# A change to a kernel

A Trainium2 kernel in raw Bass. Each change is traced through the code before it is run; then its result is given, and at the end why.

## The inputs

From the reference program:

~~~python
kernel_name = 'mk_recurrent_d2_jaxref_r4_c12e85'
~~~

The reference program's inputs, by name, type and shape:

~~~text
L0_attn_x: float32 [8, 512, 256]
L0_attn_Wq: float32 [256, 256]
L0_attn_Wk: float32 [256, 256]
L0_attn_Wv: float32 [256, 256]
L0_attn_norm_w: float32 [8, 32]
L0_attn_Wo: float32 [256, 256]
L0_attn_bo: float32 [256]
L0_attn_diff_weight: float32 []
L0_ffn_w_route: float32 [8, 256]
L0_ffn_compress: float32 [16, 256]
L0_ffn_routed: float32 [8, 256, 16]
L1_attn_W_in: float32 [3072, 256]
L1_attn_b_in: float32 [3072]
L1_attn_k_dist_emb: float32 [11, 64]
L1_attn_v_dist_emb: float32 [11, 64]
L1_attn_W_out: float32 [256, 1024]
L1_attn_b_out: float32 [256]
L1_ffn_theta: float32 [256, 256]
L1_ffn_phi: float32 [256, 256]
L1_ffn_theta_noise: float32 [256, 256]
L1_ffn_phi_noise: float32 [256, 256]
~~~

## The kernel

This version passes the check below. Parts that the changes do not touch are left out, as marked.

~~~python
from contextlib import ExitStack
import numpy as np
import concourse.bass as bass
from concourse import mybir
F32 = mybir.dt.float32
F32R = mybir.dt.float32r
I32 = mybir.dt.int32
ALU = mybir.AluOpType
ACT = mybir.ActivationFunctionType
X = mybir.AxisListType.X
P = 128
B, S, E = 8, 512, 256
KC = E // P
# ... lines 14 to 21 left out
NE, R = 8, 16
WCAT = E + NE + R
STACK = 4 * F0
MROW = 96
MROWS = 2 * HG
# ... lines 27 to 34 left out
H1 = 16
D1 = 64
HP = H1 // 2
NREL = 8
NS = 64
NT1 = S // NS
TOK = NS * B
TT = TOK // P
BLK = 32
# ... lines 44 to 47 left out
def wait(eng, sem, value):
    if not (isinstance(value, int) and value <= 0):
        eng.wait_ge(sem, value)
def stand_alone(eng, passed):
    eng.sem_inc(passed, 1)
def over_batches(eng, body, before=1):
# ... lines 54 to 86 left out
def layer0(nc, io, x1_dram):
    with ExitStack() as ctx:
        def sb(name, shape, dt=F32):
            return ctx.enter_context(nc.sbuf_tensor(name, shape, dt))
        def bank(name):
# ... lines 92 to 94 left out
        ident = sb("ident0", [P, P])
# ... lines 96 to 109 left out
        xn = sb("xn", [P, QT, E])
        xt = sb("xt", [P, KC, S])
        xt_h, xt_l = sb("xt_h", [P, KC, S], F32R), sb("xt_l", [P, KC, S], F32R)
# ... lines 113 to 131 left out
        ot = sb("ot", [P, KC, S])
# ... lines 133 to 136 left out
        xr, x1o = sb("xr", [P, QT, E]), sb("x1o", [P, 2, E])
# ... lines 138 to 141 left out
        misc = bank("misc0")
# ... lines 143 to 152 left out
        m.xt_psum = sem("xt_psum0")
        m.xt_high = sem("xt_high0")
        m.xt_low = sem("xt_low0")
# ... lines 156 to 159 left out
        m.parked = sem("parked0")
        m.stacked = sem("stacked0")
        m.v_psum = sem("v_psum0")
        m.vnew_ok = sem("vnew_ok0")
        m.v_ok = sem("v_ok0")
# ... lines 165 to 205 left out
        m.sg_ok = sem("sg_ok0")
# ... lines 207 to 299 left out
        def _(pe):
# ... lines 301 to 304 left out
            def job(kind, i, k):
                if kind == "XT":
                    pe.wait_ge(m.xn_ok, QT * (i + 1))
                    for t in range(QT):
                        mm = pe.transpose(misc[:, t * P:(t + 1) * P], xn[:, t, k * P:(k + 1) * P], ident[:, :])
                    mm.then_inc(m.xt_psum, 1)
                if kind == "PROJ":
                    hf = k
                    n = 0
                    for kc in range(KC):
                        for w, x in ((wqk_h, xt_h), (wqk_h, xt_l), (wqk_l, xt_h)):
                            mm = pe.matmul(misc[:, :], w[:, kc, hf, :], x[:, kc, :], start=(n == 0), stop=(n == 5))
                            n += 1
                    mm.then_inc(m.proj_psum, 1)
                if kind == "V":
                    if k == 0:
                        pe.wait_ge(m.xt_sum, i + 1)
                    for kc in range(KC):
                        mm = pe.matmul(misc[:, 0:WCAT], xt[:, kc, k * P:(k + 1) * P], wcat[:, kc, :],
                                       start=(kc == 0), stop=(kc == KC - 1))
                    mm.then_inc(m.v_psum, 1)
                if kind == "M":
                    pe.wait_ge(m.m_low, i + 1)
                    for c in range(QT):
                        mm = pe.matmul(misc[MROW:MROW + MROWS, c * P:(c + 1) * P],
# ... lines 330 to 332 left out
                if kind == "TD":
                    pe.wait_ge(m.d_evac, i + 1)
                    for t in range(QT):
                        mm = pe.transpose(misc[:, t * P:(t + 1) * P], dt_[:, t * P:(t + 1) * P], ident[:, :])
                    mm.then_inc(m.td_psum, 1)
                if kind == "TA":
                    pe.wait_ge(m.a_evac, HALF * (i + 1))
                    for hf in range(HALF):
                        mm = pe.transpose(misc[:, hf * P:(hf + 1) * P], at[:, hf, k * P:(k + 1) * P], ident[:, :])
                    mm.then_inc(m.ta_psum, 1)
                if kind == "OT":
                    pe.wait_ge(m.o_ok, QT * (i + 1))
                    for t in range(QT):
                        mm = pe.transpose(misc[:, t * P:(t + 1) * P], o[:, t, k * P:(k + 1) * P], ident[:, :])
                    mm.then_inc(m.ot_psum, 1)
                if kind == "ZT":
                    pe.wait_ge(m.z_ok, i + 1)
                    for t in range(QT):
                        mm = pe.transpose(misc[:, t * P:(t + 1) * P], z[:, t, :, :].rearrange("p e r -> p (e r)"),
# ... lines 352 to 373 left out
            def value_step(b, hf, c):
# ... lines 375 to 381 left out
                for h in range(HG):
                    mm = pe.matmul(a_bank[BLK * h:BLK * h + BLK, :],
# ... lines 384 to 386 left out
            def denominators(b, d):
# ... lines 388 to 391 left out
                for h in range(HG):
                    mm = pe.matmul(d_bank[BLK * h:BLK * h + BLK, :], pick[:, hf, :], sums[:, buf, h, :],
# ... lines 394 to 396 left out
            def side(kind, i, k):
# ... lines 398 to 407 left out
            def body(b):
                nonlocal prev
                last = isinstance(b, int) and b >= B - 1
# ... lines 411 to 442 left out
        def _(act):
# ... lines 444 to 456 left out
            def side(kind, i, k):
# ... lines 458 to 535 left out
        def _(dve):
# ... lines 537 to 569 left out
            for kc in range(KC):
                dve.tensor_scalar(wo[:, kc, :], wo[:, kc, :], normw[:, kc:kc + 1], one_dw[:, 0:1], ALU.mult,
                                  ALU.mult).then_inc(m.fold, 1)
            dve.tensor_scalar(bo[:, :], bo[:, :], one_dw[:, 0:1], None, ALU.mult).then_inc(m.fold, 1)
# ... lines 574 to 578 left out
            def side(kind, i, k):
                if kind == "XT":
                    dve.wait_ge(m.xt_high, KC * i + k + 1)
                    dve.tensor_tensor(xt_l[:, k, :], misc[:, :], xt_h[:, k, :].bitcast(F32),
                                      ALU.subtract).then_inc(m.xt_low, 1)
                if kind == "PROJ":
                    dve.wait_ge(m.qk_high, i + 1)
                    wait(dve, m.parked, 32 * i)
                    dve.tensor_tensor(qk_l[:, :], misc[:, :], qk_h[:, :].bitcast(F32), ALU.subtract).then_inc(m.qk_low, 1)
                if kind == "MS":
# ... lines 589 to 592 left out
                    dve.tensor_tensor(msplit[:, :, 1, :], negmax[:, k, :, :], msplit[:, :, 0, :].bitcast(F32),
                                      ALU.subtract).then_inc(m.m_low, 1)
                if kind == "VCOPY":
                    dve.wait_ge(m.vnew_ok, QT * (i + 1))
                    wait(dve, m.a_done, 16 * i)
                    dve.tensor_copy(v[:, :, :], vnew[:, :, 0:E]).then_inc(m.v_ok, 1)
# ... lines 599 to 609 left out
                if kind == "TA":
# ... lines 611 to 616 left out
                    dve.tensor_tensor(an[:, :, :, :], misc[:, :].rearrange("p (s h e) -> p s h e", s=HALF, h=HG),
                                      rec[:, k, :, :].unsqueeze(3).to_broadcast([P, HALF, HG, DH0]),
                                      ALU.mult).then_inc(m.an_ok, 1)
                    dve.wait_ge(m.an_ok, QT * i + k + 1)
                    maps = an[:, :, :, :].rearrange("p (g i) h e -> p g i (h e)", g=2)
                    dve.tensor_tensor(o[:, k, :].rearrange("p (g n) -> p g n", g=2), maps[:, :, 0, :],
                                      maps[:, :, 1, :], ALU.add).then_inc(m.o_ok, 1)
                if kind == "WF":
# ... lines 625 to 627 left out
                    dve.scalar_tensor_tensor(s_[:, k, :], misc[:, 0:E], rms[:, k:k + 1], bo[:, :],
                                             op0=ALU.mult, op1=ALU.add).then_inc(m.s_ok, 1)
                    dve.scalar_tensor_tensor(g_[:, k, :], th[:, k, :], 1.0, misc[:, E:2 * E],
                                             op0=ALU.add, op1=ALU.mult).then_inc(m.wf_gate, 1)
# ... lines 632 to 634 left out
            def gate(b):
# ... lines 636 to 640 left out
                for src, top, num, hot in ((lg, 0, 1, 1), (gt[:, 2, :, :], 2, 3, 3)):
# ... lines 642 to 645 left out
                    dve.tensor_tensor(gt[:, 0, :, :], gt[:, 0, :, :], w8, ALU.mult).then_inc(m.gate, 1)
# ... lines 647 to 652 left out
                    if top == 0:
                        dve.scalar_tensor_tensor(gt[:, 2, :, :], gt[:, 1, :, :], -3e38, lg,
                                                 op0=ALU.mult, op1=ALU.add).then_inc(m.gate, 1)
                        dve.wait_ge(m.gate, n + 1)
                        n = n + 1
                dve.tensor_tensor(gs[:, 4, :], gs[:, 2, :], gs[:, 0, :], ALU.subtract).then_inc(m.gate_d, 1)
            def gate_end(b):
                n = GATES * b + 11
                dve.wait_ge(m.gate_e, b + 1)
                dve.tensor_scalar(gs[:, 6, :], gs[:, 5, :], 1.0, None, ALU.add).then_inc(m.gate, 1)
# ... lines 663 to 665 left out
                dve.tensor_tensor(gs[:, 6, :], gs[:, 5, :], gs[:, 7, :], ALU.mult).then_inc(m.gate, 1)
                dve.tensor_tensor(gt[:, 4, :, :], gt[:, 1, :, :], wide(7), ALU.mult).then_inc(m.gate, 1)
                dve.wait_ge(m.gate, n + 4)
                dve.tensor_tensor(gt[:, 5, :, :], gt[:, 3, :, :], wide(6), ALU.mult).then_inc(m.gate, 1)
                dve.wait_ge(m.gate, n + 5)
                dve.tensor_tensor(gt[:, 6, :, :], gt[:, 4, :, :], gt[:, 5, :, :], ALU.add).then_inc(m.gate, 1)
# ... lines 672 to 684 left out
            def body(b):
                first = isinstance(b, int) and b < 1
                last = isinstance(b, int) and b >= B - 1
# ... lines 688 to 716 left out
        def _(pool):
            def rstd_of(b):
                pool.wait_ge(m.aggr, QT * (b + 1))
                wait(pool, m.xn_ok, QT * b)
                stand_alone(pool, m.pool_passed)
                pool.tensor_scalar(veps[:, :], mv[:, :, 1], LN_EPS, None, ALU.add).then_inc(m.veps_ok, 1)
                pool.wait_ge(m.veps_ok, b + 1)
                pool.tensor_tensor(rstd[:, :], veps[:, :], mhalf[:, :], ALU.pow).then_inc(m.rstd_ok, 1)
            def add_chunk(b, hf, c):
# ... lines 726 to 731 left out
                pool.tensor_tensor(sums[:, hf % 2, :, :], before, probs[:, c, :, :], ALU.add).then_inc(m.sum_ok, 1)
            def add_pair(b, c2):
                pool.wait_ge(m.exp_done, UNITS * (HALF * b + 3) + 8 * (c2 + 1))
                pool.wait_ge(m.d_done, len(D_PARTS) * b + 2 + c2)
                pool.tensor_tensor(sums[:, 1 - c2, :, :], probs[:, 2 * c2, :, :], probs[:, 2 * c2 + 1, :, :],
                                   ALU.add).then_inc(m.sum_ok, 1)
            def add_parts(b):
                pool.wait_ge(m.xt_low, KC * (b + 1))
                wait(pool, m.v_psum, QT * b)
                pool.tensor_tensor(xt[:, :, :], xt_h[:, :, :].bitcast(F32), xt_l[:, :, :].bitcast(F32),
                                   ALU.add).then_inc(m.xt_sum, 1)
            def rms_of(b):
# ... lines 744 to 746 left out
                pool.tensor_scalar(ms[:, :], ss[:, :], 1.0 / E, EPS32, ALU.mult, ALU.add).then_inc(m.ms_ok, 1)
                pool.wait_ge(m.ms_ok, b + 1)
                pool.tensor_tensor(rms[:, :], ms[:, :], mhalf[:, :], ALU.pow).then_inc(m.rms_ok, 1)
            def residual(b, k):
                pool.wait_ge(m.wf_gate, QT * b + k + 1)
                pool.tensor_tensor(g_[:, k, :], s_[:, k, :], g_[:, k, :], ALU.mult).then_inc(m.prod_ok, 1)
# ... lines 753 to 756 left out
                pool.tensor_tensor(x1o[:, k % 2, :], xr[:, k, :], g_[:, k, :], ALU.add).then_inc(m.x1_ok, 1)
# ... lines 758 to 761 left out
            def body(b):
                first = isinstance(b, int) and b < 1
                last = isinstance(b, int) and b >= B - 1
# ... lines 765 to 768 left out
                for hf in range(HALF - 1):
                    for c in range(1, 4):
                        add_chunk(b, hf, c)
                        if (hf, c) == (1, 1) and not last:
# ... lines 773 to 785 left out
                residual(B - 1, k)
def layer1_steps():
    steps = [("V", k) for k in range(2 * TT)] + [("Q", 0), ("K", 0)]
    for hp in range(HP):
# ... lines 790 to 800 stand in the diff
def layer1(nc, io, x1_dram, out):
    with ExitStack() as ctx:
        def sb(name, shape, dt=F32):
            return ctx.enter_context(nc.sbuf_tensor(name, shape, dt))
# ... lines 805 to 808 left out
        W3 = 3 * H1 * D1
        win_h, win_l = sb("win_h", [P, KC, W3], F32R), sb("win_l", [P, KC, W3], F32R)
        cs_h, cs_l = sb("cs_h", [P, KC, 2 * E], F32R), sb("cs_l", [P, KC, 2 * E], F32R)
        wout = sb("wout", [P, HP, E])
# ... lines 813 to 819 stand in the diff
        kdx = sb("kdx", [P, 2, NREL])
        mhalf, halfpi = sb("mhalf1", [P, TT]), sb("halfpi", [P, 1])
        work = sb("work", [P, KC * W3])
        v = work[:, 0:TT * H1 * D1].rearrange("p (t n) -> p t n", t=TT)
        rm = work[:, TT * H1 * D1:].rearrange("p (t h k) -> p t h k", t=TT, h=H1)
        xb, xn, xr = sb("xb1", [P, TT, E]), sb("xn1", [P, TT, E]), sb("xr1", [P, TT, E])
        stat, mv = sb("stat1", [P, TT, 6]), sb("mv1", [P, TT, 2])
        veps, rstd = sb("veps1", [P, TT]), sb("rstd1", [P, TT])
        xt = sb("xt1", [P, KC, TOK])
        xt_h, xt_l = sb("xt_h1", [P, KC, TOK], F32R), sb("xt_l1", [P, KC, TOK], F32R)
        qt, kt = sb("qt", [P, 2, TOK]), sb("kt", [P, 2, TOK])
        sc, ex = sb("sc", [P, 2, 2, TT, BLK]), sb("ex", [P, 2, 2, TT, BLK])
        mx, sm, rc = sb("mx", [P, 2, 2, TT]), sb("sm", [P, 2, 2, TT]), sb("rc", [P, 2, 2, TT])
        ec = sb("ec", [P, 2, 2, TT, NREL])
# ... lines 834 to 840 stand in the diff
        q2, th = sb("q2", [P, TT, E]), sb("th1", [P, TT, E])
        so = sb("so", [P, 2, E])
        wqn = ot[:, 0:4, :].rearrange("p a b -> p (a b)").rearrange("p (h c) -> p h c", h=HP)
        vdx = ot[:, 4:6, :].rearrange("p a b -> p (a b)").rearrange("p (h c) -> p h c", h=HP)
        kdb = ot[:, 6, 0:HP * 2 * NREL].rearrange("p (h c) -> p h c", h=HP)
        ones = ot[:, 7, 0:P]
        ang = [t[:, 0:KC, :] for t in (xb, xn)]
        noise = [t[:, 0:KC, :] for t in (q2, th)]
        turns = [xb[:, KC:2 * KC, :], xn[:, KC:2 * KC, :]]
        cs = xr[:, :, :].rearrange("p (k a) n -> p k (a n)", k=KC)
        pr = banks("pr", 2)
        s_ps = banks("s_ps", 2)
        o_ps = banks("o_ps", 2)
        misc = banks("misc1")[:, 0, :]
# ... lines 855 to 876 left out
        m.xt_psum = sem("xt_psum1")
        m.xt_high = sem("xt_high1")
        m.xt_low = sem("xt_low1")
        m.r_psum = sem("r_psum1")
        m.r_evac = sem("r_evac1")
# ... lines 882 to 884 left out
        m.v_psum = sem("v_psum1")
        m.v_ok = sem("v_ok1")
        m.qk_psum = sem("qk_psum1")
        m.qk_ok = sem("qk_ok1")
# ... lines 889 to 896 left out
        m.pc_ok = sem("pc_ok1")
        m.p_ok = sem("p_ok1")
        m.pt_ok = sem("pt_ok1")
        m.o_psum = sem("o_psum1")
        m.ot_ok = sem("ot_ok1")
        m.f_psum = sem("f_psum1")
# ... lines 903 to 907 left out
        m.p15_zero = sem("p15_zero1")
        m.p15_sum = sem("p15_sum1")
        m.pd_ok = sem("pd_ok1")
        m.pd_psum = sem("pd_psum1")
        m.pdt_ok = sem("pdt_ok1")
        m.w_psum = sem("w_psum1")
        m.so_ok = sem("so_ok1")
        m.sg_ok = sem("sg_ok1")
        m.xr_load = sem("xr_load1")
        m.x2_ok = sem("x2_ok1")
# ... lines 918 to 921 left out
        m.pool_passed = sem("pool_passed1")
        m.pe_passed = sem("pe_passed1")
        m.stored = (m.stored_even, m.stored_odd)
# ... lines 925 to 936 stand in the diff
            sp.dma_start(work[:, :].rearrange("p (k n) -> p k n", k=KC),
                         io["win"].rearrange("(k p) n -> p k n", p=P)).then_inc(m.w_load, 16)
            for dst, name in ((ang[0], "theta"), (ang[1], "phi"), (noise[0], "theta_noise"), (noise[1], "phi_noise")):
# ... lines 940 to 947 stand in the diff
            def rows(i):
                return x1_dram.rearrange("n s c -> (n s) c").rearrange("(i t p) c -> i p t c", t=TT, p=P)[i]
            def load_x(i):
# ... lines 951 to 956 left out
            def body(i):
                wait(sp, m.x2_ok, TT * i)
                stand_alone(sp, m.sp_passed)
                sp.dma_start(xr[:, :, :], rows(i)).then_inc(m.xr_load, 16)
                if not (isinstance(i, int) and i >= NT1 - 1):
                    load_x(i + 1)
                o_rows = out.rearrange("n s c -> (n s) c").rearrange("(i t p) c -> i t p c", t=TT, p=P)
# ... lines 964 to 970 stand in the diff
        @block.tensor
        def _(pe):
            pe.wait_ge(m.b_load, 16 * BLOADS)
            for hp in range(HP):
                for kc in range(KC):
                    pe.matmul(misc[:, kc * P + 2 * NREL * hp:kc * P + 2 * NREL * (hp + 1)],
                              wqn[:, hp, kc * P:(kc + 1) * P], kdx[:, :, :].rearrange("p a b -> p (a b)"),
                              start=True, stop=True)
            for hp in range(HP):
                mm = pe.matmul(fin[:, 0:E], vdx[:, hp, :], wout[:, hp, :], start=(hp == 0), stop=(hp == HP - 1))
            pe.wait_ge(m.kdb_ok, HP)
            for hp in range(HP):
                mm = pe.matmul(o_ps[:, 0, 2 * NREL * hp:2 * NREL * (hp + 1)], ones, kdb[:, hp, :],
                               start=True, stop=True)
            mm.then_inc(m.g_psum, 1)
# ... lines 986 to 989 left out
            prev_misc = [None]
            def misc_free():
                if prev_misc[0] is not None:
                    wait(pe, *drained(*prev_misc[0]))
            def three(dst, w_h, w_l, x_h, x_l, inc):
                n = 0
                for kc in range(KC):
                    for a, b in ((w_h, x_h), (w_h, x_l), (w_l, x_h)):
# ... lines 998 to 1011 stand in the diff
                    wait(pe, *drained(through_pr[n - 2][0], i, through_pr[n - 2][1]))
# ... lines 1013 to 1019 stand in the diff
                    prev_misc[0] = ("PD", i - 1, 0)
                misc_free()
                pe.wait_ge(m.xt_low, KC * (i + 1))
                for t in range(TT):
                    for kc in range(KC):
                        mm = pe.matmul(misc[:, t * P:(t + 1) * P], xt[:, kc, t * P:(t + 1) * P],
                                       gk[:, kc, :, :].rearrange("p h r -> p (h r)"), start=(kc == 0), stop=(kc == KC - 1))
                mm.then_inc(m.r_psum, 1)
                prev_misc[0] = ("R", i, 0)
                for kind, k in steps:
                    if kind == "V":
                        t, half = k // 2, k % 2
                        c = 2 * H1 * D1 + 512 * half
                        three(free_pr(i, kind, k),
                              lambda kc: xt_h[:, kc, t * P:(t + 1) * P], lambda kc: xt_l[:, kc, t * P:(t + 1) * P],
                              lambda kc: win_h[:, kc, c:c + 512], lambda kc: win_l[:, kc, c:c + 512], m.v_psum)
                    if kind in ("Q", "K"):
                        c = H1 * D1 * (kind == "K") + P * k
                        three(free_pr(i, kind, k),
                              lambda kc: win_h[:, kc, c:c + P], lambda kc: win_l[:, kc, c:c + P],
# ... lines 1040 to 1044 left out
                    if kind == "S":
                        pe.wait_ge(m.qk_ok, 2 * HP * i + 2 * k + 2)
                        wait(pe, m.sc_ok, HP * i + k)
                        stand_alone(pe, m.pe_passed)
                        for blk in range(NBLK):
                            q, t = blk % 4, blk // 4
                            for h in range(2):
                                mm = pe.matmul(s_ps[BLK * q:BLK * (q + 1), h, BLK * t:BLK * (t + 1)],
                                               qt[D1 * h:D1 * (h + 1), k % 2, BLK * blk:BLK * (blk + 1)],
                                               kt[D1 * h:D1 * (h + 1), k % 2, BLK * blk:BLK * (blk + 1)],
                                               start=True, stop=True)
                        mm.then_inc(m.s_psum, 1)
                    if kind == "AV":
                        pe.wait_ge(m.pt_ok, 4 * (HP * i + k + 1))
                        if k == 0:
                            pe.wait_ge(m.v_ok, 2 * TT * (i + 1))
                            wait(pe, m.so_ok, TT * i)
                        wait(pe, m.ot_ok, HP * i + k - 1)
                        for t in range(TT):
                            for h in range(2):
                                c = D1 * (2 * k + h)
                                mm = pe.matmul(o_ps[D1 * h:D1 * (h + 1), k % 2, P * t:P * (t + 1)],
                                               v[:, t, c:c + D1], pt[k % 2][:, h, t, :], start=True, stop=True)
                        mm.then_inc(m.o_psum, 1)
# ... lines 1069 to 1093 stand in the diff
        @block.scalar
        def _(act):
            act.wait_ge(m.w_load, 16)
            act.activation(win_h[:, :, :].rearrange("p k n -> p (k n)"), work[:, :], ACT.Copy).then_inc(m.w_high, 1)
            act.wait_ge(m.trig, 8)
            act.activation(cs[:, :, 0:E], turns[0], ACT.Sin, scale=-1.0, bias=halfpi[:, 0:1]).then_inc(m.sin_ok, 1)
            act.wait_ge(m.trig, 15)
            act.activation(cs[:, :, E:2 * E], ang[1], ACT.Sin).then_inc(m.sin_ok, 1)
            act.wait_ge(m.sin_ok, 2)
            act.activation(cs_h[:, :, :], cs, ACT.Copy).then_inc(m.cs_high, 1)
            act.wait_ge(m.g_psum, 1)
# ... lines 1105 to 1121 stand in the diff
                act.activation(ex[:, k % 2, :, :, :], sc[:, k % 2, :, :, :], ACT.Exp, scale=D1 ** -0.5).then_inc(m.ex_ok, 1)
# ... lines 1123 to 1128 stand in the diff
                        act.wait_ge(m.qk_psum, n + 1)
# ... lines 1130 to 1136 stand in the diff
                        act.activation(sq[:, k % 2, :], pr[:, through_pr.index((kind, k)) % 2, :],
                                       ACT.Square).then_inc(m.sq_ok, 1)
                    if kind == "S" and k >= 1:
                        exp_pair(i, k - 1)
                    if kind == "AV":
                        if k == HP - 2:
                            exp_pair(i, HP - 1)
# ... lines 1144 to 1157 stand in the diff
        @block.vector
        def _(dve):
            for i in range(2):
                dve.memset(pt[i][:, :, :, :], 0.0).then_inc(m.zero_pt, 1)
            dve.memset(mhalf[:, :], -0.5).then_inc(m.consts_ok, 1)
            dve.memset(halfpi[:, :], float(np.pi / 2)).then_inc(m.consts_ok, 1)
            dve.wait_ge(m.theta_load, 16 * TLOADS)
            dve.wait_ge(m.consts_ok, 2)
            n = 0
            for a in range(2):
                ops = [lambda: dve.tensor_tensor(ang[a], ang[a], noise[a], ALU.add),
                       lambda: dve.tensor_scalar(turns[a], ang[a], float(1 / (2 * np.pi)), ROUND, ALU.mult, ALU.add),
                       lambda: dve.tensor_scalar(turns[a], turns[a], ROUND, None, ALU.subtract)]
                ops += [(lambda c: lambda: dve.scalar_tensor_tensor(ang[a], turns[a], -c, ang[a], op0=ALU.mult, op1=ALU.add))(c)
                        for c in TWO_PI]
                ops += [lambda: dve.tensor_scalar(ang[a], ang[a], PI_BELOW, -PI_BELOW, ALU.min, ALU.max)]
                if a == 0:
                    ops += [lambda: dve.scalar_tensor_tensor(turns[0], ang[0], -1.0, ang[0], op0=ALU.mult, op1=ALU.max)]
                for op in ops:
                    op().then_inc(m.trig, 1)
                    n += 1
                    dve.wait_ge(m.trig, n)
            dve.wait_ge(m.w_high, 1)
            dve.tensor_tensor(win_l[:, :, :].rearrange("p k n -> p (k n)"), work[:, :],
# ... lines 1182 to 1188 stand in the diff
            dve.wait_ge(m.w_low, 1)
            dve.wait_ge(m.g_ok, 3)
            def norm_stats(i):
                dve.wait_ge(m.x_load, 16 * (i + 1))
# ... lines 1193 to 1199 left out
            def normalise(i):
                dve.wait_ge(m.rstd_ok, i + 1)
                wait(dve, m.xt_psum, KC * i)
                for t in range(TT):
# ... lines 1204 to 1214 stand in the diff
                dve.tensor_tensor(r15[:, :, :, NREL - 1:], misc[:, :].rearrange("p (t h r) -> p t h r", t=TT, h=H1),
                                  beta[:, :, :].unsqueeze(1).to_broadcast([P, TT, H1, NREL]), ALU.add).then_inc(m.r_evac, 1)
                dve.wait_ge(m.r_evac, i + 1)
                dve.tensor_copy(r15[:, :, :, 0:NREL - 1], r15[:, :, :, 2 * NREL - 2:NREL - 1:-1]).then_inc(m.r_flip, 1)
            def own_keys(i, s):
                src = r15[:, :, :, NREL - 1 - s:2 * NREL - 1 - s]
                if s == 0:
                    dve.wait_ge(m.r_flip, i + 1)
                    wait(dve, m.rm_ok, TT * i)
                    dve.tensor_scalar(rt[:, :, :, :], src, own[:, 0:1], None, ALU.mult).then_inc(m.r_sum, 1)
                else:
                    dve.wait_ge(m.r_sum, NREL * i + s)
                    dve.scalar_tensor_tensor(rt[:, :, :, :], src, own[:, s:s + 1], rt[:, :, :, :],
                                             op0=ALU.mult, op1=ALU.add).then_inc(m.r_sum, 1)
            def scores(i, k):
# ... lines 1230 to 1235 left out
                dve.tensor_tensor(a, s_ps[:, :, 0:TT * BLK].rearrange("p h (t k) -> p h t k", t=TT),
                                  rm[:, :, 2 * k:2 * k + 2, :].rearrange("p t h k -> p h t k"), ALU.add).then_inc(m.sc_ok, 1)
# ... lines 1238 to 1240 left out
                dve.tensor_tensor(a, a, mx[:, k % 2, :, :].unsqueeze(3).to_broadcast([P, 2, TT, BLK]),
                                  ALU.subtract).then_inc(m.sub_ok, 1)
            def probabilities(i, k):
# ... lines 1244 to 1246 left out
                wait(dve, m.pc_ok, n - 1)
                dve.tensor_reduce(ec[:, k % 2, :, :, :].rearrange("p h t s -> p (h t) s"),
                                  e.rearrange("p h t (n s) -> p (h t) s n", n=4), X, ALU.add).then_inc(m.ec_ok, 1)
                dve.wait_ge(m.ec_ok, n + 1)
                dve.tensor_reduce(sm[:, k % 2, :, :], ec[:, k % 2, :, :, :], X, ALU.add).then_inc(m.sm_ok, 1)
                dve.wait_ge(m.sm_ok, n + 1)
# ... lines 1253 to 1260 stand in the diff
                                  ALU.mult).then_inc(m.p_ok, 1)
                dve.wait_ge(m.p_ok, n + 1)
                wait(dve, m.o_psum, n - 1)
                for q in range(4):
# ... lines 1265 to 1314 stand in the diff
                        probabilities(i, k - 1)
                    if k == 1 and not last:
# ... lines 1317 to 1332 stand in the diff
            pool.wait_ge(m.consts_ok, 2)
            pool.wait_ge(m.x_load, 16)
            def rstd_of(i):
                pool.wait_ge(m.aggr, TT * (i + 1))
                wait(pool, m.xn_ok, i)
                stand_alone(pool, m.pool_passed)
                pool.tensor_scalar(veps[:, :], mv[:, :, 1], LN_EPS, None, ALU.add).then_inc(m.veps_ok, 1)
                pool.wait_ge(m.veps_ok, i + 1)
                pool.tensor_tensor(rstd[:, :], veps[:, :], mhalf[:, :], ALU.pow).then_inc(m.rstd_ok, 1)
            rstd_of(0)
            pool.wait_ge(m.b_load, 16 * BLOADS)
            def body(i):
                last = isinstance(i, int) and i >= NT1 - 1
                pool.wait_ge(m.r_sum, NREL * (i + 1))
                wait(pool, m.sc_ok, HP * i)
                for t in range(TT):
                    pool.tensor_tensor(rm[:, t, :, :].rearrange("p h (n s) -> p h n s", n=4),
# ... lines 1350 to 1362 stand in the diff
    kdx = np.zeros((2, D1, 2, NREL), np.float32)
    vdx = np.zeros((2, D1, HP, H1, NREL), np.float32)
    for h in range(2):
        kdx[h, :, h, :] = kd.T
        for hp in range(HP):
            vdx[h, :, hp, 2 * hp + h, :] = vd.T
    p = np.arange(P)
    key = np.arange(BLK)
# ... lines 1371 to 1378 stand in the diff
        "bout": a["L1_attn_b_out"],
        "theta": a["L1_ffn_theta"], "phi": a["L1_ffn_phi"],
        "theta_noise": a["L1_ffn_theta_noise"], "phi_noise": a["L1_ffn_phi_noise"],
        "apart": np.where((p[:, None] % BLK) // NREL == key[None, :] // NREL, 0.0, NEG).astype(np.float32),
        "own": (p[:, None] % NREL == np.arange(NREL)[None, :]).astype(np.float32),
        "ones": np.ones((P, P), np.float32),
        "ident": np.eye(P, dtype=np.float32),
    }
    return {k: np.ascontiguousarray(v) for k, v in out.items()}
def layout0(a):
    def halves(w):
        return w.reshape(2, HG, 2, F0, E).transpose(4, 0, 2, 1, 3).reshape(E, HALF, HG * F0)
# ... lines 1391 to 1414 left out
def kernel(**inputs):
# ... lines 1416 to 1419 left out
    arrays, io = {}, []
    for layer, layout in enumerate((layout0, layout1)):
        io.append({})
        for k, v in layout(a).items():
            arrays[f"in{layer}_{k}"] = v
            io[-1][k] = nc.dram_tensor(f"in{layer}_{k}", v.shape, mybir.dt.from_np(v.dtype), kind="ExternalInput").ap()
# ... lines 1426 to 1429 left out
~~~

## The check

Each version is built for the chip and then run in the instruction-level simulator with its race detector on. The run must end, and the outputs must be finite and agree with the reference within bounds. A version can fail by a data race, a semaphore race, a deadlock, NaN or inf, wrong values, a read of memory that it has not written, or a refusal by the build. The simulator fills memory that was never written with NaN and refuses most reads of bytes that still belong to an earlier tile. The race detector takes semaphore waits and drains, with what follows from them, as order. Queue order serves between TensorE's matmuls and transposes, except in the row-tile case below; on another engine it does not order a compute instruction's write after an earlier compute instruction's read, whatever the distance. It also counts as data races, when nothing orders them, two engines on one PSUM bank and 32-partition quadrant, reads included; two matmuls from different row tiles of one tiling mode into one bank and quadrant; and two Pool instructions in which different Q7 cores both read or both write the same 16 partitions, the cores being counted from each operand's start partition. A wait on an engine's compute instruction covers its earlier compute instructions. Most reads of SBUF or PSUM bytes last written under another tensor's name are refused, padding included.

## Change 1, to the kernel above

~~~diff
--- before.py
+++ after.py
@@ -790,11 +790,11 @@
         if hp + 1 < HP:
             steps += [("Q", hp + 1), ("K", hp + 1)]
         steps += [("S", hp)]
-        if hp < TT:
-            steps += [("F", hp)]
         if hp >= 2:
             steps += [("AV", hp - 2)]
-    return steps + [("AV", HP - 2), ("AV", HP - 1)]
+    return steps + [("F", 0), ("F", 1), ("AV", HP - 2), ("F", 2), ("F", 3), ("AV", HP - 1)]
+W_ORDER = (1, 2, 0, 3)
+W_DONE = {t: n + 1 for n, t in enumerate(W_ORDER)}
 TWO_PI = (6.28125, 0.0019350051879882812, 3.019916050561733e-07)
 ROUND = 1.5 * 2.0 ** 23
 PI_BELOW = 3.1415925
@@ -813,7 +813,7 @@
         gk = sb("gk", [P, KC, H1, NREL])
         ud = sb("ud", [P, E])
         beta = sb("beta", [P, H1, NREL])
-        bqk, bv, bout = sb("bqk", [P, 2 * HP]), sb("bv", [P, H1 * D1]), sb("bout", [P, E])
+        bqkv, bout = sb("bqkv", [P, 3 * HP]), sb("bout", [P, E])
         ident = sb("ident1", [P, P])
         apart = sb("apart", [P, BLK])
         own = sb("own", [P, NREL])
@@ -834,7 +834,7 @@
         pt = [sb(f"pt{i}", [P, 2, TT, P]) for i in range(2)]
         ot = sb("ot1", [P, HP, TOK])
         r15, rt = sb("r15", [P, TT, H1, 2 * NREL - 1]), sb("rt", [P, TT, H1, NREL])
-        p15, pc = sb("p15", [P, TT, H1, 2 * NREL - 1]), sb("pc", [P, TT, H1, NREL])
+        p15, pc = sb("p15", [P, H1, TT, 2 * NREL - 1]), sb("pc", [P, H1, TT, NREL])
         pd = sb("pd", [P, TT, H1, NREL])
         pdt = sb("pdt", [P, TOK])
         sq = sb("sq", [P, 2, 2 * E])
@@ -925,12 +925,12 @@
         def drained(kind, i, k):
             return {"V": (m.v_ok, 2 * TT * i + k + 1), "Q": (m.qk_ok, 2 * HP * i + 2 * k + 1),
                     "K": (m.qk_ok, 2 * HP * i + 2 * k + 2), "F": (m.sq_ok, TT * i + k + 1),
-                    "W": (m.so_ok, TT * i + k + 1), "R": (m.r_evac, i + 1), "XT": (m.xt_low, KC * i + k + 1),
+                    "W": (m.so_ok, TT * i + W_DONE.get(k, 0)), "R": (m.r_evac, i + 1), "XT": (m.xt_low, KC * i + k + 1),
                     "PD": (m.pdt_ok, i + 1)}[kind]
         steps = layer1_steps()
         through_pr = [x for x in steps if x[0] in "VQKF"] + [("W", 1), ("W", 2)]
         assert len(through_pr) % 2 == 0
-        BLOADS, TLOADS = 11, 4
+        BLOADS, TLOADS = 10, 4
         block = ctx.enter_context(nc.Block())
         @block.sync
         def _(sp):
@@ -940,8 +940,8 @@
                 sp.dma_start(dst, io[name].rearrange("(k p) n -> p k n", p=P)).then_inc(m.theta_load, 16)
             for dst, src in (
                     (wqn, io["wqn"].rearrange("(h p) c -> p h c", p=P)), (vdx, io["vdx"]), (kdx[:, :, :], io["kdx"]),
-                    (wout[:, :, :], io["wout"].rearrange("(h p) c -> p h c", p=P)), (bqk[:, :], io["bqk"]),
-                    (bv[:, :], io["bv"].partition_broadcast(P)), (bout[:, :], io["bout"].partition_broadcast(P)),
+                    (wout[:, :, :], io["wout"].rearrange("(h p) c -> p h c", p=P)), (bqkv[:, :], io["bqkv"]),
+                    (bout[:, :], io["bout"].partition_broadcast(P)),
                     (ident[:, :], io["ident"]), (apart[:, :], io["apart"]), (own[:, :], io["own"]),
                     (ones, io["ones"])):
                 sp.dma_start(dst, src).then_inc(m.b_load, 16)
@@ -964,7 +964,7 @@
                 for t in range(TT):
                     sp.wait_ge(m.x2_ok, TT * i + t + 1)
                     stand_alone(sp, m.sp_passed)
-                    sp.dma_start(o_rows[i, t], so[:, t % 2, :]).then_inc(m.stored[t % 2], 16)
+                    sp.dma_start(o_rows[i, W_ORDER[t]], so[:, t % 2, :]).then_inc(m.stored[t % 2], 16)
             over_batches(sp, body)
             for stored in m.stored:
                 sp.wait_ge(stored, 16 * NT1 * TT // 2)
@@ -998,14 +998,13 @@
                         mm = pe.matmul(dst, a(kc), b(kc), start=(n == 0), stop=(n == 3 * KC - 1))
                         n += 1
                 mm.then_inc(inc, 1)
-            def transposes(i):
+            def transposes(i, kc):
                 pe.wait_ge(m.xn_ok, i + 1)
-                for kc in range(KC):
-                    misc_free()
-                    for t in range(TT):
-                        mm = pe.transpose(misc[:, t * P:(t + 1) * P], xn[:, t, kc * P:(kc + 1) * P], ident[:, :])
-                    mm.then_inc(m.xt_psum, 1)
-                    prev_misc[0] = ("XT", i, kc)
+                misc_free()
+                for t in range(TT):
+                    mm = pe.transpose(misc[:, t * P:(t + 1) * P], xn[:, t, kc * P:(kc + 1) * P], ident[:, :])
+                mm.then_inc(m.xt_psum, 1)
+                prev_misc[0] = ("XT", i, kc)
             def free_pr(i, kind, k):
                 n = through_pr.index((kind, k))
                 if n >= 2:
@@ -1013,7 +1012,8 @@
                 elif not (isinstance(i, int) and i < 1):
                     wait(pe, *drained(through_pr[n - 2][0], i - 1, through_pr[n - 2][1]))
                 return pr[:, n % 2, :]
-            transposes(0)
+            for kc in range(KC):
+                transposes(0, kc)
             def body(i):
                 last = isinstance(i, int) and i >= NT1 - 1
                 if not isinstance(i, int):
@@ -1069,25 +1069,29 @@
                 def w_bank(t):
                     return (fin, pr[:, through_pr.index(("W", 1)) % 2, :], pr[:, through_pr.index(("W", 2)) % 2, :],
                             o_ps[:, 0, :])[t]
-                pe.wait_ge(m.ot_ok, HP * (i + 1))
                 for t in range(TT):
+                    if t < KC and not last:
+                        transposes(i + 1, t)
+                    if t == 3:
+                        pe.wait_ge(m.pd_ok, 2 * (i + 1))
+                        misc_free()
+                        for u in range(TT):
+                            mm = pe.transpose(misc[:, u * P:(u + 1) * P], pd[:, u, :, :].rearrange("p h r -> p (h r)"),
+                                              ident[:, :])
+                        mm.then_inc(m.pd_psum, 1)
+                        prev_misc[0] = ("PD", i, 0)
                     if t == 0:
                         wait(pe, m.so_ok, TT * i)
+                        pe.wait_ge(m.ot_ok, HP * i + HP - 1)
                     if t in (1, 2):
                         free_pr(i, "W", t)
                     for hp in range(HP):
+                        if t == 0 and hp == HP - 1:
+                            pe.wait_ge(m.ot_ok, HP * (i + 1))
                         pe.matmul(w_bank(t)[:, 0:E], ot[:, hp, t * P:(t + 1) * P], wout[:, hp, :],
                                   start=(hp == 0), stop=False)
-                if not last:
-                    transposes(i + 1)
-                pe.wait_ge(m.pd_ok, 2 * (i + 1))
-                misc_free()
-                for t in range(TT):
-                    mm = pe.transpose(misc[:, t * P:(t + 1) * P], pd[:, t, :, :].rearrange("p h r -> p (h r)"), ident[:, :])
-                mm.then_inc(m.pd_psum, 1)
-                prev_misc[0] = ("PD", i, 0)
                 pe.wait_ge(m.pdt_ok, i + 1)
-                for t in range(TT):
+                for t in W_ORDER:
                     pe.matmul(w_bank(t)[:, 0:E], pdt[:, t * P:(t + 1) * P], ud[:, :],
                               start=False, stop=True).then_inc(m.w_psum, 1)
             over_batches(pe, body)
@@ -1105,17 +1109,17 @@
             act.activation(gk[:, :, :, :].rearrange("p k h r -> p (k h r)"), misc[:, 0:KC * P], ACT.Copy).then_inc(m.g_ok, 1)
             act.activation(ud[:, :], fin[:, 0:E], ACT.Copy).then_inc(m.g_ok, 1)
             act.activation(beta[:, :, :].rearrange("p h r -> p (h r)"), o_ps[:, 0, 0:P], ACT.Copy).then_inc(m.g_ok, 1)
-            def transposed(i):
-                for kc in range(KC):
-                    act.wait_ge(m.xt_psum, KC * i + kc + 1)
-                    if kc == 0:
-                        wait(act, m.qk_psum, 2 * HP * i)
-                        wait(act, m.f_psum, TT * i)
-                        wait(act, m.v_psum, 2 * TT * i)
-                        wait(act, m.r_psum, i)
-                    act.activation(xt[:, kc, :], misc[:, :], ACT.Copy)
-                    act.activation(xt_h[:, kc, :], misc[:, :], ACT.Copy).then_inc(m.xt_high, 1)
-            transposed(0)
+            def transposed(i, kc):
+                act.wait_ge(m.xt_psum, KC * i + kc + 1)
+                if kc == 0:
+                    wait(act, m.qk_psum, 2 * HP * i)
+                    wait(act, m.f_psum, TT * i)
+                    wait(act, m.v_psum, 2 * TT * i)
+                    wait(act, m.r_psum, i)
+                act.activation(xt[:, kc, :], misc[:, :], ACT.Copy)
+                act.activation(xt_h[:, kc, :], misc[:, :], ACT.Copy).then_inc(m.xt_high, 1)
+            for kc in range(KC):
+                transposed(0, kc)
             def exp_pair(i, k):
                 act.wait_ge(m.sub_ok, HP * i + k + 1)
                 wait(act, m.p_ok, HP * i + k - 1)
@@ -1123,6 +1127,13 @@
             def body(i):
                 last = isinstance(i, int) and i >= NT1 - 1
                 for kind, k in steps:
+                    if kind == "V":
+                        act.wait_ge(m.v_psum, 2 * TT * i + k + 1)
+                        if k == 0:
+                            wait(act, m.o_psum, HP * i)
+                        c = 512 * (k % 2)
+                        act.activation(v[:, k // 2, c:c + 512], pr[:, through_pr.index(("V", k)) % 2, :],
+                                       ACT.Copy).then_inc(m.v_ok, 1)
                     if kind in ("Q", "K"):
                         side = int(kind == "K")
                         n = 2 * HP * i + 2 * k + side
@@ -1130,7 +1141,7 @@
                         wait(act, m.s_psum, HP * i + k - 1)
                         bank = pr[:, through_pr.index((kind, k)) % 2, :]
                         act.activation((qt, kt)[side][:, k % 2, :], bank, ACT.Identity,
-                                       bias=bqk[:, HP * side + k:HP * side + k + 1]).then_inc(m.qk_ok, 1)
+                                       bias=bqkv[:, HP * side + k:HP * side + k + 1]).then_inc(m.qk_ok, 1)
                     if kind == "F":
                         act.wait_ge(m.f_psum, TT * i + k + 1)
                         wait(act, m.q2_ok, TT * i + k - 1)
@@ -1144,14 +1155,16 @@
                         act.wait_ge(m.o_psum, HP * i + k + 1)
                         if k == 0:
                             wait(act, m.w_psum, TT * i)
-                        act.activation(ot[:, k, :], o_ps[:, k % 2, :], ACT.Copy).then_inc(m.ot_ok, 1)
+                        act.activation(ot[:, k, :], o_ps[:, k % 2, :], ACT.Identity,
+                                       bias=bqkv[:, 2 * HP + k:2 * HP + k + 1]).then_inc(m.ot_ok, 1)
+                if not last:
+                    for kc in range(KC):
+                        transposed(i + 1, kc)
                 act.wait_ge(m.q2_ok, TT * (i + 1))
                 wait(act, m.gate_ok, i)
                 act.activation(q2[:, :, :], q2[:, :, :], ACT.Sqrt).then_inc(m.sqrt_ok, 1)
                 act.wait_ge(m.sqrt_ok, i + 1)
                 act.activation(th[:, :, :], q2[:, :, :], ACT.Tanh, scale=0.5).then_inc(m.tanh_ok, 1)
-                if not last:
-                    transposed(i + 1)
                 act.wait_ge(m.pd_psum, i + 1)
                 act.activation(pdt[:, :], misc[:, :], ACT.Copy).then_inc(m.pdt_ok, 1)
             over_batches(act, body)
@@ -1182,7 +1195,7 @@
                               win_h[:, :, :].rearrange("p k n -> p (k n)").bitcast(F32), ALU.subtract).then_inc(m.w_low, 1)
             dve.wait_ge(m.b_load, 16 * BLOADS)
             for hp in range(HP):
-                dve.tensor_scalar(kdb[:, hp, :], kdx[:, :, :].rearrange("p a b -> p (a b)"), bqk[:, hp:hp + 1], None,
+                dve.tensor_scalar(kdb[:, hp, :], kdx[:, :, :].rearrange("p a b -> p (a b)"), bqkv[:, hp:hp + 1], None,
                                   ALU.mult).then_inc(m.kdb_ok, 1)
             dve.wait_ge(m.cs_high, 1)
             dve.tensor_tensor(cs_l[:, :, :], cs, cs_h[:, :, :].bitcast(F32), ALU.subtract).then_inc(m.cs_low, 1)
@@ -1204,11 +1217,10 @@
                     ins = dve.tensor_scalar(xn[:, t, :], xb[:, t, :], mv[:, t, 0:1], rstd[:, t:t + 1],
                                             ALU.subtract, ALU.mult)
                 ins.then_inc(m.xn_ok, 1)
-            def low_parts(i):
-                for kc in range(KC):
-                    dve.wait_ge(m.xt_high, KC * i + kc + 1)
-                    dve.tensor_tensor(xt_l[:, kc, :], misc[:, :], xt_h[:, kc, :].bitcast(F32),
-                                      ALU.subtract).then_inc(m.xt_low, 1)
+            def low_parts(i, kc):
+                dve.wait_ge(m.xt_high, KC * i + kc + 1)
+                dve.tensor_tensor(xt_l[:, kc, :], misc[:, :], xt_h[:, kc, :].bitcast(F32),
+                                  ALU.subtract).then_inc(m.xt_low, 1)
             def key_distances(i):
                 dve.wait_ge(m.r_psum, i + 1)
                 wait(dve, m.r_sum, NREL * i)
@@ -1253,8 +1265,8 @@
                 dve.reciprocal(rc[:, k % 2, :, :], sm[:, k % 2, :, :]).then_inc(m.rc_ok, 1)
                 dve.wait_ge(m.rc_ok, n + 1)
                 if k == 0:
-                    wait(dve, m.p15_sum, NREL * i)
-                dve.tensor_tensor(pc[:, :, 2 * k:2 * k + 2, :].rearrange("p t h s -> p h t s"), ec[:, k % 2, :, :, :],
+                    wait(dve, m.p15_sum, 2 * NREL * i)
+                dve.tensor_tensor(pc[:, 2 * k:2 * k + 2, :, :], ec[:, k % 2, :, :, :],
                                   rc[:, k % 2, :, :].unsqueeze(3).to_broadcast([P, 2, TT, NREL]), ALU.mult).then_inc(m.pc_ok, 1)
                 wait(dve, m.pt_ok, 4 * (n - 1))
                 dve.tensor_tensor(e, e, rc[:, k % 2, :, :].unsqueeze(3).to_broadcast([P, 2, TT, BLK]),
@@ -1265,50 +1277,53 @@
                     rows = slice(BLK * q, BLK * (q + 1))
                     dve.transpose(pt[k % 2][rows, :, :, :].rearrange("p h t k -> p (h t) k")[:, :, rows],
                                   e[rows, :, :, :].rearrange("p h t k -> p (h t) k")).then_inc(m.pt_ok, 1)
-            def by_distance(i):
-                wait(dve, m.pd_ok, 2 * i)
-                dve.memset(p15[:, :, :, :], 0.0).then_inc(m.p15_zero, 1)
-                dve.wait_ge(m.p15_zero, i + 1)
-                dve.wait_ge(m.pc_ok, HP * (i + 1))
+            def by_distance(i, half):
+                heads = slice(half * HP, (half + 1) * HP)
+                n = NREL * (2 * i + half)
+                if half == 0:
+                    wait(dve, m.pd_ok, 2 * i)
+                    dve.memset(p15[:, :, :, :], 0.0).then_inc(m.p15_zero, 1)
+                    dve.wait_ge(m.p15_zero, i + 1)
+                dve.wait_ge(m.pc_ok, HP * i + HP // 2 * (half + 1))
                 for s in range(NREL):
-                    wait(dve, m.p15_sum, NREL * i + s)
-                    dst = p15[:, :, :, NREL - 1 - s:2 * NREL - 1 - s]
-                    dve.scalar_tensor_tensor(dst, pc[:, :, :, :], own[:, s:s + 1], dst,
+                    wait(dve, m.p15_sum, n + s)
+                    dst = p15[:, heads, :, NREL - 1 - s:2 * NREL - 1 - s]
+                    dve.scalar_tensor_tensor(dst, pc[:, heads, :, :], own[:, s:s + 1], dst,
                                              op0=ALU.mult, op1=ALU.add).then_inc(m.p15_sum, 1)
-                dve.wait_ge(m.p15_sum, NREL * (i + 1))
+            def distances(i):
+                dve.wait_ge(m.p15_sum, 2 * NREL * (i + 1))
                 wait(dve, m.pd_psum, i)
-                dve.tensor_copy(pd[:, :, :, 0:1], p15[:, :, :, NREL - 1:NREL]).then_inc(m.pd_ok, 1)
-                dve.tensor_tensor(pd[:, :, :, 1:], p15[:, :, :, NREL:], p15[:, :, :, NREL - 2::-1], ALU.add).then_inc(m.pd_ok, 1)
-            def output(i, t):
-                dve.wait_ge(m.w_psum, TT * i + t + 1)
-                if t < 2:
-                    wait(dve, m.stored[t], 16 * 2 * i)
+                by_head = pd[:, :, :, :].rearrange("p t h r -> p h t r")
+                dve.tensor_copy(by_head[:, :, :, 0:1], p15[:, :, :, NREL - 1:NREL]).then_inc(m.pd_ok, 1)
+                dve.tensor_tensor(by_head[:, :, :, 1:], p15[:, :, :, NREL:], p15[:, :, :, NREL - 2::-1], ALU.add).then_inc(m.pd_ok, 1)
+            def read_output(i, n):
+                t = W_ORDER[n]
+                dve.wait_ge(m.w_psum, TT * i + n + 1)
+                if n < 2:
+                    wait(dve, m.stored[n], 16 * 2 * i)
                 else:
-                    dve.wait_ge(m.stored[t % 2], 16 * (2 * i + 1))
+                    dve.wait_ge(m.stored[n % 2], 16 * (2 * i + 1))
                 bank = (fin, pr[:, through_pr.index(("W", 1)) % 2, :], pr[:, through_pr.index(("W", 2)) % 2, :],
                         o_ps[:, 0, :])[t]
-                dve.tensor_tensor(so[:, t % 2, :], bank[:, 0:E], bout[:, :], ALU.add).then_inc(m.so_ok, 1)
-                dve.wait_ge(m.so_ok, TT * i + t + 1)
-                dve.scalar_tensor_tensor(so[:, t % 2, :], so[:, t % 2, :], 0.5, q2[:, t, :], op0=ALU.mult,
+                dve.tensor_tensor(so[:, n % 2, :], bank[:, 0:E], bout[:, :], ALU.add).then_inc(m.so_ok, 1)
+            def gate_output(i, n):
+                t = W_ORDER[n]
+                dve.wait_ge(m.so_ok, TT * i + n + 1)
+                dve.scalar_tensor_tensor(so[:, n % 2, :], so[:, n % 2, :], 0.5, q2[:, t, :], op0=ALU.mult,
                                          op1=ALU.mult).then_inc(m.sg_ok, 1)
-                dve.wait_ge(m.sg_ok, TT * i + t + 1)
-                if t == 0:
+                dve.wait_ge(m.sg_ok, TT * i + n + 1)
+                if n == 0:
                     dve.wait_ge(m.xr_load, 16 * (i + 1))
-                dve.tensor_tensor(so[:, t % 2, :], so[:, t % 2, :], xr[:, t, :], ALU.add).then_inc(m.x2_ok, 1)
+                dve.tensor_tensor(so[:, n % 2, :], so[:, n % 2, :], xr[:, t, :], ALU.add).then_inc(m.x2_ok, 1)
             norm_stats(0)
             normalise(0)
-            low_parts(0)
+            for kc in range(KC):
+                low_parts(0, kc)
             def body(i):
                 last = isinstance(i, int) and i >= NT1 - 1
                 key_distances(i)
-                for k in range(2 * TT):
-                    dve.wait_ge(m.v_psum, 2 * TT * i + k + 1)
-                    if k == 0:
-                        wait(dve, m.o_psum, HP * i)
-                    t, half = k // 2, k % 2
-                    dve.tensor_tensor(v[:, t, 512 * half:512 * (half + 1)], pr[:, through_pr.index(("V", k)) % 2, :],
-                                      bv[:, 512 * half:512 * (half + 1)], ALU.add).then_inc(m.v_ok, 1)
-                    own_keys(i, k)
+                for s in range(NREL):
+                    own_keys(i, s)
                 for k in range(HP):
                     scores(i, k)
                     if k >= 1:
@@ -1317,16 +1332,24 @@
                         norm_stats(i + 1)
                     if k == 3 and not last:
                         normalise(i + 1)
+                    if k == 5:
+                        by_distance(i, 0)
                 probabilities(i, HP - 1)
-                by_distance(i)
+                if not last:
+                    low_parts(i + 1, 0)
+                by_distance(i, 1)
+                distances(i)
+                if not last:
+                    low_parts(i + 1, 1)
                 dve.wait_ge(m.tanh_ok, i + 1)
                 dve.scalar_tensor_tensor(q2[:, :, :], th[:, :, :], 1.0, q2[:, :, :], op0=ALU.add,
                                          op1=ALU.mult).then_inc(m.gate_ok, 1)
                 dve.wait_ge(m.gate_ok, i + 1)
-                if not last:
-                    low_parts(i + 1)
-                for t in range(TT):
-                    output(i, t)
+                for n in (0, 2):
+                    read_output(i, n)
+                    read_output(i, n + 1)
+                    gate_output(i, n)
+                    gate_output(i, n + 1)
             over_batches(dve, body)
         @block.gpsimd
         def _(pool):
@@ -1350,13 +1373,13 @@
                                        rt[:, t, :, :].unsqueeze(2).to_broadcast([P, H1, 4, NREL]),
                                        apart[:, :].rearrange("p (n s) -> p n s", n=4).unsqueeze(1).to_broadcast([P, H1, 4, NREL]),
                                        ALU.add).then_inc(m.rm_ok, 1)
+                if not last:
+                    rstd_of(i + 1)
                 for t in range(TT):
                     pool.wait_ge(m.sq_ok, TT * i + t + 1)
                     if t == 0:
                         wait(pool, m.x2_ok, TT * i)
                     pool.tensor_tensor(q2[:, t, :], sq[:, t % 2, 0:E], sq[:, t % 2, E:2 * E], ALU.add).then_inc(m.q2_ok, 1)
-                if not last:
-                    rstd_of(i + 1)
             over_batches(pool, body)
 def layout1(a):
     kd, vd = a["L1_attn_k_dist_emb"][:NREL], a["L1_attn_v_dist_emb"][:NREL]
@@ -1371,8 +1394,7 @@
     out = {
         "win": a["L1_attn_W_in"].T,
         "wqn": a["L1_attn_W_in"][:H1 * D1],
-        "bqk": a["L1_attn_b_in"][:2 * H1 * D1].reshape(2 * HP, P).T,
-        "bv": a["L1_attn_b_in"][2 * H1 * D1:],
+        "bqkv": a["L1_attn_b_in"].reshape(3 * HP, P).T,
         "kdx": kdx.reshape(P, 2, NREL),
         "vdx": vdx.reshape(P, HP, H1 * NREL),
         "wout": a["L1_attn_W_out"].T,
~~~

### Trace

1. Hunks in order.
- `layer1_steps`: F leaves the head-pair loop; the tail is F0, F1, AV6, F2, F3, AV7. `W_ORDER`, `W_DONE` are added.
- `bqk` and `bv` merge into `bqkv` [128, 24].
- `p15`, `pc` become head-major.
- `drained("W")`, `BLOADS` 10, and the DMA list change.
- SP stores row tile `W_ORDER[t]`.
- PE: transposes are split per `kc` and, with the PD transposes, placed among the W groups; the final matmuls use `W_ORDER`.
- ACT: V evacuation arrives, the V bias moves to `ot`, and `transposed` precedes Sqrt.
- DVE: V evacuation leaves; `low_parts`, `by_distance`, `distances` and the output are split.
- Pool: `rstd_of(i + 1)` precedes the q2 loop.
- Host: `bqkv` layout.

2. `through_pr` indices: V0–V7 are 0–7, Q0/K0 to Q7/K7 are 8–23, F0–F3 are 24–27, W1 is 28, W2 is 29. The total is 30, so the assertion holds. W1 lies on pr0, W2 on pr1. F0 waits for Q7's `qk_ok`, F1 for K7's, F2 for `sq_ok` 4i+1, W1 for F2 (4i+3), W2 for F3 (4i+4). V0 of the next tile waits for W1 at `so_ok` 4(i-1)+1, since `W_DONE` = {1:1, 2:2, 0:3, 3:4}; V1 waits for W2 at +2. `read_output(i, 0)` reads t=1 on pr0 and increments first; n=1 reads t=2 on pr1. The counts name the right bank.

3. V on ACT: `act.wait_ge(m.v_psum, 2 * TT * i + k + 1)`, then Copy into `v`. For k=0 `wait(act, m.o_psum, HP * i)` covers the previous tile's AV reads. `v` is part of `work`: could DVE's `win_l` subtraction still be reading `work` at i=0? V0's matmuls read `win_l`, whose writer increments `w_low`; PE's wait for it falls in unprinted setup lines, which this diff leaves alone and which the earlier V path needed as well. Granting it, `v_psum` follows that read, and ACT's own read of `work` precedes it through `w_high`. `v_ok` now has ACT as its sole producer, eight per tile. AV waits for 8(i+1).

4. Did DVE lose an order with its `v_psum` waits? Its remaining writes carry their own: `rt` waits for `rm_ok`, `pt` for `o_psum`, `pc` for `p15_sum`. `own_keys` still runs s=0..7, as 2*TT was 8. The `pt` memsets precede the `trig` waits, which cover them.

5. Bias: a row of probabilities is `e` times the reciprocal of its own sum, so it sums to one and the V bias may be added after AV. AV puts head 2k+h at partitions 64h, thus partition p of `ot[:, k, :]` is feature 128k+p. Column 16+k of `reshape(3 * HP, P).T` is `b_in[2048 + 128k + p]`. This matches. `ud` comes from `vdx` and never held `bv`. The load list has wqn, vdx, kdx, wout, bqkv, bout, ident, apart, own, ones: ten. ACT's first read of `bqkv` follows `g_psum`, and PE waited for `b_load` before that. Identity with a pointer bias on a PSUM input is a form the Q/K lines use, and the Trainium skill lets ScalarE read any dtype from PSUM.

6. Could the late F lock the engines? With F last, `sq_ok` arrives after S7, while `normalise(i+1)` runs at k=3 and needs `rstd_ok`. Pool now runs `rstd_of(i + 1)` before waiting for `sq_ok`; it needs `aggr` from `norm_stats(i+1)` at k=1, already past. `x_load` for i+1 is issued by SP before it waits for this tile's stores. ACT's sequence S7/exp6, AV5, F0, F1, exp7, AV6, F2, F3, AV7: F2 needs `q2_ok` 4i+1, which Pool gives after F0's `sq_ok`. exp7 needs `scores(7)`, which needs only S7 and Pool's completed `rm`. No cycle there.

7. The `misc` chain for tile i. R is freed by `r_evac`, then PE transposes kc=0 after `xn_ok` i+2. ACT after AV7 writes `xt`, `xt_h`; DVE after `probabilities(i, 7)` writes `xt_l`. PE runs W0, waits for that `xt_low`, transposes kc=1. DVE does `by_distance(i, 1)` and `distances(i)`, giving `pd_ok`, then `low_parts(i + 1, 1)`. PE runs W1, W2, waits for `pd_ok` and `xt_low` 2(i+1)+2, transposes PD. ACT after Tanh copies `pdt`. Tanh needs q2, which Pool makes from F3. Every arrow goes forward. On the last tile PD waits for `r_evac`, since prev_misc is R.

8. Are `xt`, `xt_h`, `xt_l` overwritten while tile i uses them? ACT waits at kc=0 for all of `qk_psum`, `f_psum`, `v_psum`, and `r_psum`. DVE follows through `xt_high`, whose instruction also covers ACT's first read of `misc`. `xn` is rewritten only after `xt_psum` 2(i+1). Held.

9. W groups: W0 uses hp 0–6 after `ot_ok` 8i+7 and hp 7 after 8i+8. W3 goes to `o_ps[:, 0, :]`, last read for AV6, which `ot_ok` 8i+7 covers. The four groups are in separate banks, and the PD and XT transposes are in `misc`. The Trainium skill confines a first-matmul clear to one bank, so the partial sums survive until the `start=False` matmul. These operands span 128 rows, so no row-tile issue joins the new neighbours.

10. Distances: `pc[:, 2k:2k+2]` is [128,2,4,8], like `ec`. Half 0 at k=5 waits for `pc_ok` 8i+4, produced by `probabilities(3)`; `probabilities(4)` has also issued. Heads 0–7 are pairs 0–3. Its sums count 16i+1..16i+8; half 1 first waits for 16i+8, then reaches 16(i+1), the value `distances` awaits. The memset waits for `pd_ok` 2i and is issued once. Next tile's pc write waits for 16(i+1). Does the permuted `by_head` exceed the operand form? It has three free dims [16,4,7] of steps 8, 128, 1; the replaced pc write was a `tensor_tensor` with [2,4,8] of those very steps. Reverse slice 6..0 gives seven elements, matching 8..14. PE still reads `pd` token-major with (h r).

11. Output: n=0,1 are read into so[0], so[1], then gated in place after `so_ok`, `sg_ok`. n=2 waits for stored[0] at 16(2i+1), reached once SP stores n=0 on `x2_ok` 4i+1; n=3 likewise on odd. SP writes n to row tile `W_ORDER[n]`, and q2, xr are indexed by the same t. Each `w_psum` increment follows W_ORDER, so bank reads and PE writes stay on different banks. Pool rewrites q2 only after `x2_ok` 4i.

12. Pool's moved `rstd_of` keeps its `xn_ok` i+1 wait, so `rstd` is not overwritten before `normalise(i)` has read it; that wait also orders the earlier read of `veps`.

13. Forecast: no fault was found. The riskiest new access is ACT's write of `v` over `work` and from pr, closed by `v_psum` and `o_psum`. The second is the `misc` interleave, closed by `misc_free()` and the split `low_parts`. The unprinted setup waits and `over_batches` leave a small remainder. The version should pass.

Verdict before the run: it passes the check (chance of passing: 88 in 100).

### Result

The version passed the check.

## Why change 1 passed

A near version deadlocked:

~~~text
DeadlockException: Deadlock detected!
simulate(): machine quiescent with 9 timeline(s) still parked — deadlock:
  Core 0: DVE waits for PL, PL waits for ACT, ACT waits for DVE.
  The program has branches, so an instruction said to be still to come may never run.
  Core 0: DVE is stuck at I-8665 (EventSemaphore, just before kernel.py:1217): rstd_ok1 (Sem187) is 1 and must be >= 2. PL I-9596 (TensorTensor, kernel.py:1364) would add 1, but comes 6 instructions after I-9584, where PL is stuck; 1 more instruction would add to it.
[cut]
~~~

From that version to this one:

~~~diff
--- before.py
+++ after.py
@@ -1374,4 +1374,6 @@
                                        apart[:, :].rearrange("p (n s) -> p n s", n=4).unsqueeze(1).to_broadcast([P, H1, 4, NREL]),
                                        ALU.add).then_inc(m.rm_ok, 1)
+                if not last:
+                    rstd_of(i + 1)
                 for t in range(TT):
                     pool.wait_ge(m.sq_ok, TT * i + t + 1)
@@ -1379,6 +1381,4 @@
                         wait(pool, m.x2_ok, TT * i)
                     pool.tensor_tensor(q2[:, t, :], sq[:, t % 2, 0:E], sq[:, t % 2, E:2 * E], ALU.add).then_inc(m.q2_ok, 1)
-                if not last:
-                    rstd_of(i + 1)
             over_batches(pool, body)
 def layout1(a):
~~~

The easiest place to break is Pool's order around the late F steps. With F0 placed after S7, `pool.wait_ge(m.sq_ok, TT * i + t + 1)` cannot be met until ACT is through almost the whole head loop. DVE needs the next tile's `rstd` far earlier: `normalise(i + 1)` runs at `k == 3`. The line that keeps this right is `rstd_of(i + 1)` placed before Pool's q2 loop. Its inputs, `aggr` from `norm_stats(i+1)` at `k == 1` and `xn_ok` i+1, do not depend on F.

The near version had the call after that loop. The message shows the ring: DVE stuck with `rstd_ok1` at 1, needing 2; Pool stuck at I-9584, six instructions before I-9596, which would add the 1; ACT waiting for DVE. Pool's wait is likely F0's `sq_ok`. ACT likely stops in `exp_pair(0, 4)` on `sub_ok` 5, because DVE has done only scores 0 to 3. In the kernel before the change F0 to F3 stood in the first four head steps, which kept the later call safe. The deciding rule shows in the message, which puts I-9596 behind the stuck I-9584: each engine takes its queue in order, so a wait holds back everything behind it.

On a chip. No chip run of this version is shown, and a pass in the simulator leaves that open.

The trace in hindsight. Step 6 decided it: it found that Pool "now runs `rstd_of(i + 1)` before waiting for `sq_ok`", the exact move that the near version lacked.

One false statement there: exp7 needs `scores(7)`, "which needs only S7 and Pool's completed `rm`". DVE's queue also puts `probabilities(i, 5)` ahead of it, with `wait(dve, m.o_psum, n - 1)`, that is `o_psum` 8i+4 from AV3, and `by_distance(i, 0)` and `normalise(i+1)`. These are all met before F0, so the conclusion stands.

Step 3 rested on an unprinted wait for `w_low`, and step 6 on the left-out body of `load_x`. The pass settles both for the checker, and step 13's remainder. Step 13 ranked the `v` write and the `misc` interleave above the Pool order.

To carry over. When a producer step is moved late in one engine's queue, look at every engine that waits for it and check what stands behind that wait: anything needed earlier in the loop, such as the next tile's `rstd`, must be issued ahead of it.
